# A change to a kernel

A Trainium2 kernel in Tile for eight cores. Each change is traced through the code before it is run; then its result is given, and at the end why.

## The inputs

From the reference program:

~~~python
kernel_name = 'mk_adj_preln_d2_adj_r2_fa68f9'
~~~

The reference program's inputs, by name, type and shape, before any split over the cores:

~~~text
x: bfloat16 [16, 512, 256]
adj: bfloat16 [512, 512]
L0_gnn_w_qkv: bfloat16 [256, 768]
L0_gnn_w_proj: bfloat16 [256, 256]
L0_gnn_b_proj: bfloat16 [256]
L0_gnn_ln_gamma: bfloat16 [256]
L0_gnn_ln_beta: bfloat16 [256]
L1_gnn_Wq: bfloat16 [256, 256]
L1_gnn_bq: bfloat16 [256]
L1_gnn_Wk: bfloat16 [256, 256]
L1_gnn_bk: bfloat16 [256]
L1_gnn_Wv: bfloat16 [256, 256]
L1_gnn_bv: bfloat16 [256]
L1_gnn_Wo: bfloat16 [256, 256]
L1_gnn_bo: bfloat16 [256]
~~~

## The kernel

This version passes the check below.

~~~python
import concourse.bass as bass
import concourse.tile as tile
from concourse import mybir
F32 = mybir.dt.float32
BF16 = mybir.dt.bfloat16
ALU = mybir.AluOpType
AF = mybir.ActivationFunctionType
SCALE = 32.0 ** -0.5
EPS = 1e-5
NEG = -1.0e9
def input_shard_spec():
    return {"x": (("core_a", "core_b", "hbm"), None, None)}
def mask_on_pe(l, b, hf, g, kp):
    return kp == 1 and g == 0
def kernel(tc, ins, outs):
    nc = tc.nc
    out = outs[0]
    with (
        tc.sbuf_pool(name="const", bufs=1) as cp,
        tc.sbuf_pool(name="work", bufs=2) as wp,
        tc.psum_pool(name="ps_s", bufs=2) as ps_s,
        tc.psum_pool(name="ps_o", bufs=2) as ps_o,
        tc.psum_pool(name="ps_m", bufs=2) as ps_m,
    ):
        xs = [cp.tile([128, 4, 256], BF16, name=f"x{b}") for b in range(2)]
        xv = [ins["x"][b].rearrange("(p t) d -> p t d", t=4) for b in range(2)]
        wqkv = cp.tile([128, 2, 768], BF16, name="wqkv")
        adj = cp.tile([128, 4, 512], BF16, name="adj")
        nc.sync.dma_start(out=xs[0][:, 0:2, :], in_=xv[0][:, 0:2, :])
        nc.scalar.dma_start(out=xs[0][:, 2:4, :], in_=xv[0][:, 2:4, :])
        nc.sync.dma_start(out=wqkv[:], in_=ins["L0_gnn_w_qkv"][:].rearrange("(c p) n -> p c n", p=128))
        nc.scalar.dma_start(out=adj[:], in_=ins["adj"][:].rearrange("(p t) d -> p t d", t=4))
        nc.sync.dma_start(out=xs[1][:], in_=xv[1])
        W = {}
        for n in ("L0_gnn_w_proj", "L1_gnn_Wq", "L1_gnn_Wk", "L1_gnn_Wv", "L1_gnn_Wo"):
            W[n] = cp.tile([128, 2, 256], BF16, name="w" + n)
        bc = {}
        for n in ("L0_gnn_b_proj", "L0_gnn_ln_gamma", "L0_gnn_ln_beta", "L1_gnn_bv", "L1_gnn_bo"):
            bc[n] = cp.tile([128, 256], BF16, name="b" + n)
        bcol, braw = {}, {}
        for n in ("L1_gnn_bq", "L1_gnn_bk"):
            braw[n] = cp.tile([128, 2], BF16, name="r" + n)
            bcol[n] = cp.tile([128, 2], F32, name="c" + n)
        def ldw(n):
            nc.sync.dma_start(out=W[n][:], in_=ins[n][:].rearrange("(c p) n -> p c n", p=128))
        def ldb(n):
            nc.sync.dma_start(out=bc[n][:], in_=ins[n][:].unsqueeze(0).broadcast_to([128, 256]))
        ldb("L0_gnn_ln_beta")
        ldw("L0_gnn_w_proj")
        ldb("L0_gnn_b_proj")
        ldb("L0_gnn_ln_gamma")
        for n in ("L1_gnn_Wq", "L1_gnn_Wk", "L1_gnn_Wv"):
            ldw(n)
        for n in ("L1_gnn_bq", "L1_gnn_bk"):
            nc.sync.dma_start(out=braw[n][:], in_=ins[n][:].rearrange("(c p) -> p c", p=128))
        ldb("L1_gnn_bv")
        ldw("L1_gnn_Wo")
        ldb("L1_gnn_bo")
        ident = cp.tile([128, 128], BF16, name="ident")
        nc.gpsimd.memset(ident[:], 0.0)
        nc.gpsimd.affine_select(out=ident[:], in_=ident[:], compare_op=ALU.not_equal, fill=1.0,
                                base=0, pattern=[[-1, 128]], channel_multiplier=1)
        mhalf = cp.tile([128, 4], F32, name="mhalf")
        nc.gpsimd.memset(mhalf[:], -0.5)
        vaug = {}
        for l in range(2):
            for b in range(2):
                vaug[l, b] = cp.tile([128, 4, 8, 33], BF16, name=f"vaug{l}{b}")
                nc.gpsimd.memset(vaug[l, b][:, :, :, 32:33], 1.0)
        for n in ("L1_gnn_bq", "L1_gnn_bk"):
            nc.gpsimd.tensor_copy(bcol[n][:], braw[n][:])
        maskT = cp.tile([128, 4, 512], BF16, name="maskT")
        maskB = cp.tile([128, 4, 512], BF16, name="maskB")
        def masks():
            for kt in range(4):
                mp = ps_m.tile([128, 4, 128], BF16, name="mp", tag="m")
                for t in range(4):
                    nc.tensor.transpose(mp[:, t, :], adj[:, t, :].rearrange("p (a k) -> p a k", k=4)[:, :, kt], ident[:])
                nc.vector.tensor_copy(maskT[:, kt, :], mp[:].rearrange("p t a -> p (t a)"))
                nc.gpsimd.tensor_scalar(maskB[:, kt, :], maskT[:, kt, :], -NEG, NEG, ALU.mult, ALU.add)
        def rstd_of(mv, tag, on_pool=True):
            n = 2
            ve = wp.tile([128, n], F32, name="ve" + tag, tag="ve")
            rstd = wp.tile([128, n], F32, name="rstd" + tag, tag="rstd", bufs=3)
            nc.gpsimd.tensor_scalar(ve[:], mv[:, :, 1], 1.0, EPS, ALU.mult, ALU.add)
            nc.gpsimd.tensor_tensor(rstd[:], ve[:], mhalf[:, 0:n], ALU.pow)
            nmr = wp.tile([128, n], F32, name="nmr" + tag, tag="nmr", bufs=3)
            nc.vector.scalar_tensor_tensor(nmr[:], mv[:, :, 0], -1.0, rstd[:], ALU.mult, ALU.mult)
            return rstd, nmr
        def stats(src, tag):
            mv = wp.tile([128, 2, 2], F32, name="mv" + tag, tag="mv", bufs=3)
            for t in range(2):
                st = wp.tile([128, 6], F32, name="st", tag="st", bufs=4)
                nc.vector.bn_stats(st[:], src[:, t, :])
                nc.vector.bn_aggr(mv[:, t, :], st[:])
            return mv
        class Pro:
            pass
        def pro_half(l, b, X, hf, pr):
            if hf == 0:
                pr.hT = wp.tile([128, 2, 512], BF16, name=f"hT{l}{b}", tag="hT")
            tag = f"{l}{b}{hf}"
            mv = stats(X, tag)
            rstd, nmr = rstd_of(mv, tag)
            h = wp.tile([128, 2, 256], BF16, name="h" + tag, tag="h", bufs=3)
            eng = nc.vector if (l == 0 and b == 0) else nc.gpsimd
            for t in range(2):
                eng.tensor_scalar(h[:, t, :], X[:, t, :], rstd[:, t:t + 1], nmr[:, t:t + 1], ALU.mult, ALU.add)
            hp = ps_m.tile([128, 2, 256], BF16, name="hp", tag="m")
            for t in range(2):
                for c in range(2):
                    nc.tensor.transpose(hp[:, c, t * 128:(t + 1) * 128], h[:, t, c * 128:(c + 1) * 128], ident[:])
            nc.vector.tensor_scalar(pr.hT[:, :, hf * 256:(hf + 1) * 256], hp[:], 0.0, None, ALU.max)
        def pro_v(l, b, hf, pr):
            va = vaug[l, b]
            vp = ps_m.tile([128, 2, 256], F32, name="vp", tag="m")
            for j in range(2):
                t = hf * 2 + j
                for c in range(2):
                    w = wqkv[:, c, 512:768] if l == 0 else W["L1_gnn_Wv"][:, c, :]
                    nc.tensor.matmul(vp[:, j, :], pr.hT[:, c, t * 128:(t + 1) * 128], w, start=(c == 0), stop=(c == 1))
            dst = va[:, 2 * hf:2 * hf + 2, :, 0:32]
            src = vp[:].rearrange("p t (h d) -> p t h d", d=32)
            if l == 0:
                nc.vector.tensor_copy(dst, src)
            else:
                bv = bc["L1_gnn_bv"][:].rearrange("p (h d) -> p h d", d=32).unsqueeze(1).broadcast_to([128, 2, 8, 32])
                nc.vector.tensor_tensor(dst, src, bv, ALU.add)
        def pro_qk(l, b, pr):
            pr.qT = wp.tile([128, 2, 512], BF16, name=f"qT{l}{b}", tag="qT")
            pr.kT = wp.tile([128, 2, 512], BF16, name=f"kT{l}{b}", tag="kT")
            for g in range(2):
                for dst, nm, off in ((pr.qT, "q", 0), (pr.kT, "k", 256)):
                    pp = ps_m.tile([128, 512], F32, name="pp", tag="m")
                    for c in range(2):
                        if l == 0:
                            w = wqkv[:, c, off + g * 128: off + (g + 1) * 128]
                        else:
                            w = W["L1_gnn_W" + nm][:, c, g * 128:(g + 1) * 128]
                        nc.tensor.matmul(pp[:], w, pr.hT[:, c, :], start=(c == 0), stop=(c == 1))
                    if l == 0:
                        if nm == "q":
                            nc.scalar.copy(dst[:, g, :], pp[:])
                        else:
                            nc.vector.tensor_copy(dst[:, g, :], pp[:])
                    else:
                        bia = bcol["L1_gnn_b" + nm][:, g:g + 1]
                        if nm == "q":
                            nc.scalar.activation(dst[:, g, :], pp[:], AF.Identity, bias=bia)
                        else:
                            nc.vector.tensor_scalar(dst[:, g, :], pp[:], bia, None, ALU.add)
        def attn_half(l, b, hf, pr):
            va = vaug[l, b]
            oT = wp.tile([128, 2, 256], BF16, name=f"oT{l}{b}{hf}", tag="oT")
            q0 = hf * 256
            for g in range(2):
                O = ps_o.tile([128, 2, 256], F32, name="O", tag="O")
                for kp in range(2):
                    pe_mask = mask_on_pe(l, b, hf, g, kp)
                    P = wp.tile([128, 4, 2, 256], BF16, name="P", tag="P", bufs=6)
                    mk = maskT[:, 2 * kp:2 * kp + 2, q0:q0 + 256]
                    for hp in range(2):
                        S = ps_s.tile([128, 2, 2, 256], F32, name="S", tag="S")
                        if pe_mask:
                            for j in range(2):
                                nc.tensor.matmul(S[:, j, :, :], ident[:], maskB[:, 2 * kp:2 * kp + 2, q0:q0 + 256],
                                                 start=True, stop=False, skip_group_check=True)
                        for k2 in range(2):
                            kt = kp * 2 + k2
                            for j in range(2):
                                h = hp * 2 + j
                                nc.tensor.matmul(S[:, j, k2, :], pr.kT[32 * h:32 * h + 32, g, kt * 128:(kt + 1) * 128],
                                                 pr.qT[32 * h:32 * h + 32, g, q0:q0 + 256],
                                                 start=(not pe_mask and k2 == 0), stop=True, skip_group_check=True)
                        nc.scalar.activation(P[:, 2 * hp:2 * hp + 2, :, :], S[:], AF.Exp, scale=SCALE)
                    if not pe_mask:
                        nc.vector.tensor_tensor(P[:, 0:3], P[:, 0:3], mk.unsqueeze(1).broadcast_to([128, 3, 2, 256]), ALU.mult)
                        nc.gpsimd.tensor_tensor(P[:, 3], P[:, 3], mk, ALU.mult)
                    for k2 in range(2):
                        kt = kp * 2 + k2
                        for h in range(4):
                            for j in range(2):
                                nc.tensor.matmul(O[:, j, h * 33:(h + 1) * 33], P[:, h, k2, j * 128:(j + 1) * 128],
                                                 va[:, kt, 4 * g + h, :],
                                                 start=(kp == 0 and k2 == 0 and j == 0 and h == 0),
                                                 stop=(kp == 1 and k2 == 1), skip_group_check=True)
                rz = wp.tile([128, 2, 4], F32, name="rz", tag="rz")
                Ov = O[:, :, 0:132].rearrange("p q (h d) -> p q h d", d=33)
                nc.vector.reciprocal(rz[:], Ov[:, :, :, 32])
                osb = wp.tile([128, 2, 128], BF16, name="osb", tag="osb")
                nc.vector.tensor_tensor(osb[:].rearrange("p q (h d) -> p q h d", d=32), Ov[:, :, :, 0:32],
                                        rz[:].unsqueeze(3).broadcast_to([128, 2, 4, 32]), ALU.mult)
                op = ps_m.tile([128, 256], BF16, name="op", tag="m")
                for j in range(2):
                    nc.tensor.transpose(op[:, j * 128:(j + 1) * 128], osb[:, j, :], ident[:])
                nc.vector.tensor_copy(oT[:, g, :], op[:])
            return oT
        def project(oT, w):
            pr = ps_m.tile([128, 2, 256], F32, name="pr", tag="m")
            for j in range(2):
                for c in range(2):
                    nc.tensor.matmul(pr[:, j, :], oT[:, c, j * 128:(j + 1) * 128], w[:, c, :], start=(c == 0), stop=(c == 1))
            return pr
        def b2(t):
            return t[:].unsqueeze(1).broadcast_to([128, 2, 256])
        xb, x1, x1b = {}, {}, {}
        def epi0(b, hf, oT):
            t0 = 2 * hf
            pr = project(oT, W["L0_gnn_w_proj"])
            o = wp.tile([128, 2, 256], F32, name=f"o{b}{hf}", tag="o")
            nc.vector.tensor_tensor(o[:], pr[:], b2(bc["L0_gnn_b_proj"]), ALU.add)
            mv = stats(o, f"e{b}{hf}")
            rstd, nmr = rstd_of(mv, f"e{b}{hf}")
            z = wp.tile([128, 2, 256], BF16, name=f"z{b}{hf}", tag="z")
            xo = wp.tile([128, 2, 256], F32, name=f"xo{b}{hf}", tag="xo")
            X1 = cp.tile([128, 2, 256], F32, name=f"x1_{b}{hf}")
            nc.gpsimd.tensor_tensor(xo[:], o[:], xb[b][:, t0:t0 + 2, :], ALU.add)
            for t in range(2):
                nc.gpsimd.tensor_scalar(z[:, t, :], o[:, t, :], rstd[:, t:t + 1], nmr[:, t:t + 1], ALU.mult, ALU.add)
            nc.vector.tensor_tensor(z[:], z[:], b2(bc["L0_gnn_ln_gamma"]), ALU.mult)
            nc.vector.tensor_tensor(X1[:], z[:], xo[:], ALU.add)
            return X1
        every = {(b, hf): cp.tile([128, 8, 512], BF16, name=f"every{b}{hf}") for b in range(2) for hf in range(2)}
        outv = out[:].rearrange("(r b) (p t) d -> b p r (t d)", b=2, t=4)
        def epi1(b, hf, oT):
            pr = project(oT, W["L1_gnn_Wo"])
            fin = wp.tile([128, 2, 256], BF16, name=f"fin{b}{hf}", tag="fin")
            nc.vector.tensor_tensor(fin[:], pr[:], x1b[b, hf][:], ALU.add)
            ev = every[b, hf]
            with tc.collective(replica_groups=[list(range(8))], shared_outs=[ev[:]], sems=1) as cc:
                (recv,) = cc.sems
                inc = cc.remote_dma_broadcast_einops(ev[:], fin[:].rearrange("p t d -> p (t d)"), remote_sem=recv, repeat="R p f -> S p R f")
                cc.wait_inc(recv, inc, acquire=[ev[:]])
            nc.sync.dma_start(out=outv[b][:, :, hf * 512:(hf + 1) * 512], in_=ev[:])
        def make_xb(b):
            xb[b] = cp.tile([128, 4, 256], F32, name=f"xb{b}")
            nc.gpsimd.tensor_tensor(xb[b][:], xs[b][:], bc["L0_gnn_ln_beta"][:].unsqueeze(1).broadcast_to([128, 4, 256]), ALU.add)
        def make_x1b(b, hf):
            x1b[b, hf] = cp.tile([128, 2, 256], F32, name=f"x1b{b}{hf}")
            nc.gpsimd.tensor_tensor(x1b[b, hf][:], x1[b, hf][:], b2(bc["L1_gnn_bo"]), ALU.add)
        pros = {(l, b): Pro() for l in range(2) for b in range(2)}
        def pro0(b):
            for hf in range(2):
                pro_half(0, b, xs[b][:, 2 * hf:2 * hf + 2, :], hf, pros[0, b])
            pro_qk(0, b, pros[0, b])
            for hf in range(2):
                pro_v(0, b, hf, pros[0, b])
        def layer0(b):
            for hf in range(2):
                oT = attn_half(0, b, hf, pros[0, b])
                x1[b, hf] = epi0(b, hf, oT)
                pro_half(1, b, x1[b, hf], hf, pros[1, b])
                pro_v(1, b, hf, pros[1, b])
            pro_qk(1, b, pros[1, b])
        pro0(0)
        masks()
        make_xb(0)
        make_xb(1)
        pro0(1)
        layer0(0)
        layer0(1)
        for b in range(2):
            for hf in range(2):
                make_x1b(b, hf)
        for b in range(2):
            for hf in range(2):
                oT = attn_half(1, b, hf, pros[1, b])
                epi1(b, hf, oT)
~~~

## The check

Each version is built for the chip and then run in the instruction-level simulator with its race detector on. The run must end, and the outputs must be finite and agree with the reference within bounds. A version can fail by a data race, a semaphore race, a deadlock, NaN or inf, wrong values, a read of memory that it has not written, or a refusal by the build. The simulator fills memory that was never written with NaN and refuses most reads of bytes that still belong to an earlier tile. Tile gives a tile its slot at its first write; tiles of one tag take their slots in the order in which the code first writes them, while other ready work may be reordered; a deadlock over slots is found when the kernel is built.

## Change 1, to the kernel above

~~~diff
--- before.py
+++ after.py
@@ -3,15 +3,30 @@
 from concourse import mybir
 F32 = mybir.dt.float32
 BF16 = mybir.dt.bfloat16
+NEG = -1.0e9
 ALU = mybir.AluOpType
 AF = mybir.ActivationFunctionType
 SCALE = 32.0 ** -0.5
 EPS = 1e-5
-NEG = -1.0e9
+LAG = 3
 def input_shard_spec():
     return {"x": (("core_a", "core_b", "hbm"), None, None)}
-def mask_on_pe(l, b, hf, g, kp):
-    return kp == 1 and g == 0
+def unit_list():
+    us = []
+    for l in range(2):
+        for b in range(2):
+            for hf in range(2):
+                if (l, b, hf) == (0, 0, 0):
+                    us += [(l, b, hf, g, kp, hp) for kp in range(2) for g in range(2) for hp in range(2)]
+                else:
+                    us += [(l, b, hf, g, kp, hp) for g in range(2) for kp in range(2) for hp in range(2)]
+    return us
+def mask_engine(l, b, hf, i):
+    if l == 0:
+        return "VGVEGVVG"[i]
+    if (b, hf) == (1, 1):
+        return "VGVVGVVV"[i]
+    return "VGVVGVVG"[i]
 def kernel(tc, ins, outs):
     nc = tc.nc
     out = outs[0]
@@ -21,7 +36,9 @@
         tc.psum_pool(name="ps_s", bufs=2) as ps_s,
         tc.psum_pool(name="ps_o", bufs=2) as ps_o,
         tc.psum_pool(name="ps_m", bufs=2) as ps_m,
+        tc.manual_schedule(engines={mybir.EngineType.PE}),
     ):
+        nc.scalar.preload_act_table_set("natural_log_exp_and_others")
         xs = [cp.tile([128, 4, 256], BF16, name=f"x{b}") for b in range(2)]
         xv = [ins["x"][b].rearrange("(p t) d -> p t d", t=4) for b in range(2)]
         wqkv = cp.tile([128, 2, 768], BF16, name="wqkv")
@@ -35,10 +52,10 @@
         for n in ("L0_gnn_w_proj", "L1_gnn_Wq", "L1_gnn_Wk", "L1_gnn_Wv", "L1_gnn_Wo"):
             W[n] = cp.tile([128, 2, 256], BF16, name="w" + n)
         bc = {}
-        for n in ("L0_gnn_b_proj", "L0_gnn_ln_gamma", "L0_gnn_ln_beta", "L1_gnn_bv", "L1_gnn_bo"):
+        for n in ("L0_gnn_b_proj", "L0_gnn_ln_gamma", "L0_gnn_ln_beta", "L1_gnn_bo"):
             bc[n] = cp.tile([128, 256], BF16, name="b" + n)
         bcol, braw = {}, {}
-        for n in ("L1_gnn_bq", "L1_gnn_bk"):
+        for n in ("L1_gnn_bq", "L1_gnn_bk", "L1_gnn_bv"):
             braw[n] = cp.tile([128, 2], BF16, name="r" + n)
             bcol[n] = cp.tile([128, 2], F32, name="c" + n)
         def ldw(n):
@@ -49,220 +66,315 @@
         ldw("L0_gnn_w_proj")
         ldb("L0_gnn_b_proj")
         ldb("L0_gnn_ln_gamma")
-        for n in ("L1_gnn_Wq", "L1_gnn_Wk", "L1_gnn_Wv"):
+        for n in ("L1_gnn_Wv", "L1_gnn_Wk", "L1_gnn_Wq"):
             ldw(n)
-        for n in ("L1_gnn_bq", "L1_gnn_bk"):
+        for n in ("L1_gnn_bq", "L1_gnn_bk", "L1_gnn_bv"):
             nc.sync.dma_start(out=braw[n][:], in_=ins[n][:].rearrange("(c p) -> p c", p=128))
-        ldb("L1_gnn_bv")
         ldw("L1_gnn_Wo")
         ldb("L1_gnn_bo")
         ident = cp.tile([128, 128], BF16, name="ident")
         nc.gpsimd.memset(ident[:], 0.0)
         nc.gpsimd.affine_select(out=ident[:], in_=ident[:], compare_op=ALU.not_equal, fill=1.0,
                                 base=0, pattern=[[-1, 128]], channel_multiplier=1)
-        mhalf = cp.tile([128, 4], F32, name="mhalf")
-        nc.gpsimd.memset(mhalf[:], -0.5)
+        epsc = cp.tile([128, 1], F32, name="epsc")
+        nc.gpsimd.memset(epsc[:], EPS)
+        inv = cp.tile([128, 128], BF16, name="inv")
+        nc.gpsimd.memset(inv[:], 1.0 / 128.0)
         vaug = {}
         for l in range(2):
             for b in range(2):
                 vaug[l, b] = cp.tile([128, 4, 8, 33], BF16, name=f"vaug{l}{b}")
                 nc.gpsimd.memset(vaug[l, b][:, :, :, 32:33], 1.0)
-        for n in ("L1_gnn_bq", "L1_gnn_bk"):
-            nc.gpsimd.tensor_copy(bcol[n][:], braw[n][:])
         maskT = cp.tile([128, 4, 512], BF16, name="maskT")
         maskB = cp.tile([128, 4, 512], BF16, name="maskB")
-        def masks():
+        def masks(hf):
             for kt in range(4):
-                mp = ps_m.tile([128, 4, 128], BF16, name="mp", tag="m")
-                for t in range(4):
-                    nc.tensor.transpose(mp[:, t, :], adj[:, t, :].rearrange("p (a k) -> p a k", k=4)[:, :, kt], ident[:])
-                nc.vector.tensor_copy(maskT[:, kt, :], mp[:].rearrange("p t a -> p (t a)"))
-                nc.gpsimd.tensor_scalar(maskB[:, kt, :], maskT[:, kt, :], -NEG, NEG, ALU.mult, ALU.add)
-        def rstd_of(mv, tag, on_pool=True):
-            n = 2
-            ve = wp.tile([128, n], F32, name="ve" + tag, tag="ve")
-            rstd = wp.tile([128, n], F32, name="rstd" + tag, tag="rstd", bufs=3)
-            nc.gpsimd.tensor_scalar(ve[:], mv[:, :, 1], 1.0, EPS, ALU.mult, ALU.add)
-            nc.gpsimd.tensor_tensor(rstd[:], ve[:], mhalf[:, 0:n], ALU.pow)
-            nmr = wp.tile([128, n], F32, name="nmr" + tag, tag="nmr", bufs=3)
-            nc.vector.scalar_tensor_tensor(nmr[:], mv[:, :, 0], -1.0, rstd[:], ALU.mult, ALU.mult)
-            return rstd, nmr
-        def stats(src, tag):
-            mv = wp.tile([128, 2, 2], F32, name="mv" + tag, tag="mv", bufs=3)
+                mp = ps_m.tile([128, 2, 128], BF16, name="mp", tag="m")
+                for j in range(2):
+                    t = 2 * hf + j
+                    nc.tensor.transpose(mp[:, j, :], adj[:, t, :].rearrange("p (a k) -> p a k", k=4)[:, :, kt], ident[:])
+                nc.vector.tensor_scalar(maskT[:, kt, hf * 256:(hf + 1) * 256],
+                                        mp[:].rearrange("p t a -> p (t a)"), 0.0, None, ALU.not_equal)
+                nc.gpsimd.tensor_scalar(maskB[:, kt, hf * 256:(hf + 1) * 256], maskT[:, kt, hf * 256:(hf + 1) * 256],
+                                        -NEG, NEG, ALU.mult, ALU.add)
+                if kt % 2 == 1:
+                    yield 0
+        def ln_stats(src, tag):
+            mv = wp.tile([128, 2, 2], F32, name="mv" + tag, tag="mv", bufs=4)
             for t in range(2):
                 st = wp.tile([128, 6], F32, name="st", tag="st", bufs=4)
                 nc.vector.bn_stats(st[:], src[:, t, :])
                 nc.vector.bn_aggr(mv[:, t, :], st[:])
-            return mv
+            rstd = wp.tile([128, 2], F32, name="rstd" + tag, tag="rstd", bufs=4)
+            nc.scalar.activation(rstd[:], mv[:, :, 1], AF.Ln, bias=epsc[:])
+            nc.scalar.activation(rstd[:], rstd[:], AF.Exp, scale=-0.5)
+            return mv, rstd
         class Pro:
             pass
-        def pro_half(l, b, X, hf, pr):
-            if hf == 0:
-                pr.hT = wp.tile([128, 2, 512], BF16, name=f"hT{l}{b}", tag="hT")
-            tag = f"{l}{b}{hf}"
-            mv = stats(X, tag)
-            rstd, nmr = rstd_of(mv, tag)
-            h = wp.tile([128, 2, 256], BF16, name="h" + tag, tag="h", bufs=3)
+        pros = {(l, b): Pro() for l in range(2) for b in range(2)}
+        for l in range(2):
+            for b in range(2):
+                pr = pros[l, b]
+                pr.done = set()
+                pr.h = {}
+                pr.hT = cp.tile([128, 2, 512], BF16, name=f"hT{l}{b}")
+                pr.qk = cp.tile([128, 2, 2, 512], BF16, name=f"qk{l}{b}")
+        def pro_h(l, b, hf, X):
+            pr = pros[l, b]
+            mv, rstd = ln_stats(X, f"{l}{b}{hf}")
+            h = wp.tile([128, 2, 256], BF16, name=f"h{l}{b}{hf}", tag="h", bufs=3)
             eng = nc.vector if (l == 0 and b == 0) else nc.gpsimd
             for t in range(2):
-                eng.tensor_scalar(h[:, t, :], X[:, t, :], rstd[:, t:t + 1], nmr[:, t:t + 1], ALU.mult, ALU.add)
+                eng.tensor_scalar(h[:, t, :], X[:, t, :], mv[:, t, 0:1], rstd[:, t:t + 1], ALU.subtract, ALU.mult)
+            pr.h[hf] = h
+        def pro_hT(l, b, hf):
+            pr = pros[l, b]
             hp = ps_m.tile([128, 2, 256], BF16, name="hp", tag="m")
             for t in range(2):
                 for c in range(2):
-                    nc.tensor.transpose(hp[:, c, t * 128:(t + 1) * 128], h[:, t, c * 128:(c + 1) * 128], ident[:])
+                    nc.tensor.transpose(hp[:, c, t * 128:(t + 1) * 128], pr.h[hf][:, t, c * 128:(c + 1) * 128], ident[:])
             nc.vector.tensor_scalar(pr.hT[:, :, hf * 256:(hf + 1) * 256], hp[:], 0.0, None, ALU.max)
-        def pro_v(l, b, hf, pr):
-            va = vaug[l, b]
+        def pro_qk(l, b, hf, g):
+            pr = pros[l, b]
+            pr.done.add(("qk", hf, g))
+            pp = ps_m.tile([128, 2, 256], F32, name="pp", tag="m")
+            for i, nm in enumerate("qk"):
+                for c in range(2):
+                    if l == 0:
+                        w = wqkv[:, c, i * 256 + g * 128: i * 256 + (g + 1) * 128]
+                    else:
+                        w = W["L1_gnn_W" + nm][:, c, g * 128:(g + 1) * 128]
+                    nc.tensor.matmul(pp[:, i, :], w, pr.hT[:, c, hf * 256:(hf + 1) * 256], start=(c == 0), stop=(c == 1))
+            dst = pr.qk[:, :, g, hf * 256:(hf + 1) * 256]
+            if l == 0 and b == 0:
+                nc.scalar.copy(dst[:, 0], pp[:, 0, :])
+                nc.vector.tensor_copy(dst[:, 1], pp[:, 1, :])
+            elif l == 0:
+                nc.vector.tensor_copy(dst, pp[:])
+            else:
+                for i, nm in enumerate("qk"):
+                    nc.vector.tensor_scalar(dst[:, i], pp[:, i, :], bcol["L1_gnn_b" + nm][:, g:g + 1], None, ALU.add)
+        def pro_v(l, b, hf):
+            pr = pros[l, b]
+            pr.done.add(("v", hf))
             vp = ps_m.tile([128, 2, 256], F32, name="vp", tag="m")
             for j in range(2):
                 t = hf * 2 + j
                 for c in range(2):
                     w = wqkv[:, c, 512:768] if l == 0 else W["L1_gnn_Wv"][:, c, :]
                     nc.tensor.matmul(vp[:, j, :], pr.hT[:, c, t * 128:(t + 1) * 128], w, start=(c == 0), stop=(c == 1))
-            dst = va[:, 2 * hf:2 * hf + 2, :, 0:32]
+            dst = vaug[l, b][:, 2 * hf:2 * hf + 2, :, 0:32]
             src = vp[:].rearrange("p t (h d) -> p t h d", d=32)
             if l == 0:
                 nc.vector.tensor_copy(dst, src)
             else:
-                bv = bc["L1_gnn_bv"][:].rearrange("p (h d) -> p h d", d=32).unsqueeze(1).broadcast_to([128, 2, 8, 32])
-                nc.vector.tensor_tensor(dst, src, bv, ALU.add)
-        def pro_qk(l, b, pr):
-            pr.qT = wp.tile([128, 2, 512], BF16, name=f"qT{l}{b}", tag="qT")
-            pr.kT = wp.tile([128, 2, 512], BF16, name=f"kT{l}{b}", tag="kT")
+                nc.scalar.copy(dst, src)
+        def pro_rest(l, b, hf):
+            pro_hT(l, b, hf)
+            yield 1
             for g in range(2):
-                for dst, nm, off in ((pr.qT, "q", 0), (pr.kT, "k", 256)):
-                    pp = ps_m.tile([128, 512], F32, name="pp", tag="m")
-                    for c in range(2):
-                        if l == 0:
-                            w = wqkv[:, c, off + g * 128: off + (g + 1) * 128]
-                        else:
-                            w = W["L1_gnn_W" + nm][:, c, g * 128:(g + 1) * 128]
-                        nc.tensor.matmul(pp[:], w, pr.hT[:, c, :], start=(c == 0), stop=(c == 1))
-                    if l == 0:
-                        if nm == "q":
-                            nc.scalar.copy(dst[:, g, :], pp[:])
-                        else:
-                            nc.vector.tensor_copy(dst[:, g, :], pp[:])
-                    else:
-                        bia = bcol["L1_gnn_b" + nm][:, g:g + 1]
-                        if nm == "q":
-                            nc.scalar.activation(dst[:, g, :], pp[:], AF.Identity, bias=bia)
-                        else:
-                            nc.vector.tensor_scalar(dst[:, g, :], pp[:], bia, None, ALU.add)
-        def attn_half(l, b, hf, pr):
-            va = vaug[l, b]
-            oT = wp.tile([128, 2, 256], BF16, name=f"oT{l}{b}{hf}", tag="oT")
+                pro_qk(l, b, hf, g)
+                yield 0
+            pro_v(l, b, hf)
+            yield 0
+        def project(oT, w, brow):
+            pr = ps_m.tile([128, 2, 256], F32, name="pr", tag="m")
+            for j in range(2):
+                nc.tensor.matmul(pr[:, j, :], inv[:], brow, start=True, stop=False)
+                for c in range(2):
+                    nc.tensor.matmul(pr[:, j, :], oT[:, c, j * 128:(j + 1) * 128], w[:, c, :], start=False, stop=(c == 1))
+            return pr
+        def b2(t):
+            return t[:].unsqueeze(1).broadcast_to([128, 2, 256])
+        xb, x1 = {}, {}
+        crow = cp.tile([128, 256], BF16, name="crow")
+        bvb = cp.tile([128, 2, 128], BF16, name="bvb")
+        def make_crow():
+            for n in ("L1_gnn_bq", "L1_gnn_bk", "L1_gnn_bv"):
+                nc.gpsimd.tensor_copy(bcol[n][:], braw[n][:])
+            for c in range(2):
+                nc.gpsimd.tensor_scalar(bvb[:, c, :], inv[:], 128.0, bcol["L1_gnn_bv"][:, c:c + 1], ALU.mult, ALU.mult)
+            yield 2
+            pc = ps_m.tile([128, 256], F32, name="pc", tag="m")
+            for c in range(2):
+                nc.tensor.matmul(pc[:], bvb[:, c, :], W["L1_gnn_Wo"][:, c, :], start=(c == 0), stop=(c == 1))
+            nc.vector.tensor_tensor(crow[:], pc[:], bc["L1_gnn_bo"][:], ALU.add)
+            yield 0
+        def make_xb(b):
+            xb[b] = cp.tile([128, 4, 256], F32, name=f"xb{b}")
+            nc.gpsimd.tensor_tensor(xb[b][:], xs[b][:], bc["L0_gnn_ln_beta"][:].unsqueeze(1).broadcast_to([128, 4, 256]), ALU.add)
+        every = {(b, hf): cp.tile([128, 8, 512], BF16, name=f"every{b}{hf}") for b in range(2) for hf in range(2)}
+        outv = out[:].rearrange("(r b) (p t) d -> b p r (t d)", b=2, t=4)
+        def emit_scores(u, e):
+            l, b, hf, g, kp, hp = u
+            qk = pros[l, b].qk
             q0 = hf * 256
-            for g in range(2):
-                O = ps_o.tile([128, 2, 256], F32, name="O", tag="O")
-                for kp in range(2):
-                    pe_mask = mask_on_pe(l, b, hf, g, kp)
-                    P = wp.tile([128, 4, 2, 256], BF16, name="P", tag="P", bufs=6)
-                    mk = maskT[:, 2 * kp:2 * kp + 2, q0:q0 + 256]
-                    for hp in range(2):
-                        S = ps_s.tile([128, 2, 2, 256], F32, name="S", tag="S")
-                        if pe_mask:
-                            for j in range(2):
-                                nc.tensor.matmul(S[:, j, :, :], ident[:], maskB[:, 2 * kp:2 * kp + 2, q0:q0 + 256],
-                                                 start=True, stop=False, skip_group_check=True)
-                        for k2 in range(2):
-                            kt = kp * 2 + k2
-                            for j in range(2):
-                                h = hp * 2 + j
-                                nc.tensor.matmul(S[:, j, k2, :], pr.kT[32 * h:32 * h + 32, g, kt * 128:(kt + 1) * 128],
-                                                 pr.qT[32 * h:32 * h + 32, g, q0:q0 + 256],
-                                                 start=(not pe_mask and k2 == 0), stop=True, skip_group_check=True)
-                        nc.scalar.activation(P[:, 2 * hp:2 * hp + 2, :, :], S[:], AF.Exp, scale=SCALE)
-                    if not pe_mask:
-                        nc.vector.tensor_tensor(P[:, 0:3], P[:, 0:3], mk.unsqueeze(1).broadcast_to([128, 3, 2, 256]), ALU.mult)
-                        nc.gpsimd.tensor_tensor(P[:, 3], P[:, 3], mk, ALU.mult)
-                    for k2 in range(2):
-                        kt = kp * 2 + k2
-                        for h in range(4):
-                            for j in range(2):
-                                nc.tensor.matmul(O[:, j, h * 33:(h + 1) * 33], P[:, h, k2, j * 128:(j + 1) * 128],
-                                                 va[:, kt, 4 * g + h, :],
-                                                 start=(kp == 0 and k2 == 0 and j == 0 and h == 0),
-                                                 stop=(kp == 1 and k2 == 1), skip_group_check=True)
+            S = ps_s.tile([128, 2, 2, 256], F32, name="S", tag="S")
+            if e == "E":
+                for j in range(2):
+                    nc.tensor.matmul(S[:, j, :, :], ident[:], maskB[:, 2 * kp:2 * kp + 2, q0:q0 + 256],
+                                     start=True, stop=False, skip_group_check=True)
+            for k2 in range(2):
+                kt = kp * 2 + k2
+                for j in range(2):
+                    h = hp * 2 + j
+                    nc.tensor.matmul(S[:, j, k2, :], qk[32 * h:32 * h + 32, 1, g, kt * 128:(kt + 1) * 128],
+                                     qk[32 * h:32 * h + 32, 0, g, q0:q0 + 256],
+                                     start=(e != "E" and k2 == 0), stop=True, skip_group_check=True)
+            P = wp.tile([128, 2, 2, 256], BF16, name="P", tag="P", bufs=8)
+            nc.scalar.activation(P[:], S[:], AF.Exp, scale=SCALE)
+            return P
+        def emit_mask(u, P, e):
+            l, b, hf, g, kp, hp = u
+            mk = maskT[:, 2 * kp:2 * kp + 2, hf * 256:(hf + 1) * 256]
+            eng = nc.vector if e == "V" else nc.gpsimd
+            eng.tensor_tensor(P[:], P[:], mk.unsqueeze(1).broadcast_to([128, 2, 2, 256]), ALU.mult)
+        Ot, left, oTs = {}, {}, {}
+        def emit_pv(u, P):
+            l, b, hf, g, kp, hp = u
+            key = (l, b, hf, g)
+            first = key not in Ot
+            if first:
+                Ot[key] = ps_o.tile([128, 2, 256], F32, name="O", tag="O")
+                left[key] = 4
+            O = Ot[key]
+            left[key] -= 1
+            for k2 in range(2):
+                kt = kp * 2 + k2
+                for jh in range(2):
+                    h = hp * 2 + jh
+                    for j in range(2):
+                        nc.tensor.matmul(O[:, j, h * 33:(h + 1) * 33], P[:, jh, k2, j * 128:(j + 1) * 128],
+                                         vaug[l, b][:, kt, 4 * g + h, :],
+                                         start=(first and k2 == 0 and jh == 0 and j == 0),
+                                         stop=(left[key] == 0 and k2 == 1), skip_group_check=True)
+            if left[key] == 0:
                 rz = wp.tile([128, 2, 4], F32, name="rz", tag="rz")
                 Ov = O[:, :, 0:132].rearrange("p q (h d) -> p q h d", d=33)
                 nc.vector.reciprocal(rz[:], Ov[:, :, :, 32])
-                osb = wp.tile([128, 2, 128], BF16, name="osb", tag="osb")
+                osb = wp.tile([128, 2, 128], BF16, name="osb", tag="osb", bufs=3)
                 nc.vector.tensor_tensor(osb[:].rearrange("p q (h d) -> p q h d", d=32), Ov[:, :, :, 0:32],
                                         rz[:].unsqueeze(3).broadcast_to([128, 2, 4, 32]), ALU.mult)
-                op = ps_m.tile([128, 256], BF16, name="op", tag="m")
-                for j in range(2):
-                    nc.tensor.transpose(op[:, j * 128:(j + 1) * 128], osb[:, j, :], ident[:])
-                nc.vector.tensor_copy(oT[:, g, :], op[:])
-            return oT
-        def project(oT, w):
-            pr = ps_m.tile([128, 2, 256], F32, name="pr", tag="m")
+                return finish_g(key, osb)
+            return None
+        def finish_g(key, osb):
+            l, b, hf, g = key
+            yield 1
+            op = ps_m.tile([128, 256], BF16, name="op", tag="m")
             for j in range(2):
-                for c in range(2):
-                    nc.tensor.matmul(pr[:, j, :], oT[:, c, j * 128:(j + 1) * 128], w[:, c, :], start=(c == 0), stop=(c == 1))
-            return pr
-        def b2(t):
-            return t[:].unsqueeze(1).broadcast_to([128, 2, 256])
-        xb, x1, x1b = {}, {}, {}
+                nc.tensor.transpose(op[:, j * 128:(j + 1) * 128], osb[:, j, :], ident[:])
+            if (l, b, hf) not in oTs:
+                oTs[l, b, hf] = wp.tile([128, 2, 256], BF16, name=f"oT{l}{b}{hf}", tag="oT")
+                fin = False
+            else:
+                fin = True
+            oT = oTs[l, b, hf]
+            nc.vector.tensor_copy(oT[:, g, :], op[:])
+            yield 1
+            if fin:
+                if l == 0:
+                    yield from epi0(b, hf, oT)
+                else:
+                    yield from epi1(b, hf, oT)
         def epi0(b, hf, oT):
             t0 = 2 * hf
-            pr = project(oT, W["L0_gnn_w_proj"])
-            o = wp.tile([128, 2, 256], F32, name=f"o{b}{hf}", tag="o")
-            nc.vector.tensor_tensor(o[:], pr[:], b2(bc["L0_gnn_b_proj"]), ALU.add)
-            mv = stats(o, f"e{b}{hf}")
-            rstd, nmr = rstd_of(mv, f"e{b}{hf}")
+            pr = project(oT, W["L0_gnn_w_proj"], bc["L0_gnn_b_proj"][:])
+            mv, rstd = ln_stats(pr, f"e{b}{hf}")
+            xo = wp.tile([128, 2, 256], F32, name=f"xo{b}{hf}", tag="xo")
+            nc.vector.tensor_tensor(xo[:], pr[:], xb[b][:, t0:t0 + 2, :], ALU.add)
+            nmr = wp.tile([128, 2], F32, name="nmr", tag="nmr")
+            nc.vector.scalar_tensor_tensor(nmr[:], mv[:, :, 0], -1.0, rstd[:], ALU.mult, ALU.mult)
             z = wp.tile([128, 2, 256], BF16, name=f"z{b}{hf}", tag="z")
-            xo = wp.tile([128, 2, 256], F32, name=f"xo{b}{hf}", tag="xo")
+            for t in range(2):
+                nc.scalar.activation(z[:, t, :], pr[:, t, :], AF.Identity, bias=nmr[:, t:t + 1], scale=rstd[:, t:t + 1])
+            nc.vector.tensor_tensor(z[:], z[:], b2(bc["L0_gnn_ln_gamma"]), ALU.mult)
             X1 = cp.tile([128, 2, 256], F32, name=f"x1_{b}{hf}")
-            nc.gpsimd.tensor_tensor(xo[:], o[:], xb[b][:, t0:t0 + 2, :], ALU.add)
-            for t in range(2):
-                nc.gpsimd.tensor_scalar(z[:, t, :], o[:, t, :], rstd[:, t:t + 1], nmr[:, t:t + 1], ALU.mult, ALU.add)
-            nc.vector.tensor_tensor(z[:], z[:], b2(bc["L0_gnn_ln_gamma"]), ALU.mult)
-            nc.vector.tensor_tensor(X1[:], z[:], xo[:], ALU.add)
-            return X1
-        every = {(b, hf): cp.tile([128, 8, 512], BF16, name=f"every{b}{hf}") for b in range(2) for hf in range(2)}
-        outv = out[:].rearrange("(r b) (p t) d -> b p r (t d)", b=2, t=4)
+            nc.gpsimd.tensor_tensor(X1[:], z[:], xo[:], ALU.add)
+            x1[b, hf] = X1
+            pro_h(1, b, hf, X1)
+            add(pro_rest(1, b, hf), now[0] + 7, 32 + 16 * b)
+            yield 0
         def epi1(b, hf, oT):
-            pr = project(oT, W["L1_gnn_Wo"])
+            pr = project(oT, W["L1_gnn_Wo"], crow[:])
             fin = wp.tile([128, 2, 256], BF16, name=f"fin{b}{hf}", tag="fin")
-            nc.vector.tensor_tensor(fin[:], pr[:], x1b[b, hf][:], ALU.add)
+            nc.vector.tensor_tensor(fin[:], pr[:], x1[b, hf][:], ALU.add)
             ev = every[b, hf]
             with tc.collective(replica_groups=[list(range(8))], shared_outs=[ev[:]], sems=1) as cc:
                 (recv,) = cc.sems
                 inc = cc.remote_dma_broadcast_einops(ev[:], fin[:].rearrange("p t d -> p (t d)"), remote_sem=recv, repeat="R p f -> S p R f")
                 cc.wait_inc(recv, inc, acquire=[ev[:]])
             nc.sync.dma_start(out=outv[b][:, :, hf * 512:(hf + 1) * 512], in_=ev[:])
-        def make_xb(b):
-            xb[b] = cp.tile([128, 4, 256], F32, name=f"xb{b}")
-            nc.gpsimd.tensor_tensor(xb[b][:], xs[b][:], bc["L0_gnn_ln_beta"][:].unsqueeze(1).broadcast_to([128, 4, 256]), ALU.add)
-        def make_x1b(b, hf):
-            x1b[b, hf] = cp.tile([128, 2, 256], F32, name=f"x1b{b}{hf}")
-            nc.gpsimd.tensor_tensor(x1b[b, hf][:], x1[b, hf][:], b2(bc["L1_gnn_bo"]), ALU.add)
-        pros = {(l, b): Pro() for l in range(2) for b in range(2)}
-        def pro0(b):
+            yield 0
+        active = []
+        now = [0]
+        def add(gen, at, deadline):
+            active.append([at, gen, deadline])
+        def run_fillers(slot, n):
+            while n > 0:
+                ready = [e for e in active if e[0] <= slot]
+                if not ready:
+                    return
+                e = min(ready, key=lambda e: e[2])
+                try:
+                    e[0] = slot + next(e[1])
+                except StopIteration:
+                    active.remove(e)
+                    continue
+                n -= 1
+        def force(done, what, slot):
+            while what not in done:
+                e = min(active, key=lambda e: e[2])
+                print("forced", what, "at", slot)
+                try:
+                    e[0] = slot + next(e[1])
+                except StopIteration:
+                    active.remove(e)
+        def pro0b1():
             for hf in range(2):
-                pro_half(0, b, xs[b][:, 2 * hf:2 * hf + 2, :], hf, pros[0, b])
-            pro_qk(0, b, pros[0, b])
-            for hf in range(2):
-                pro_v(0, b, hf, pros[0, b])
-        def layer0(b):
-            for hf in range(2):
-                oT = attn_half(0, b, hf, pros[0, b])
-                x1[b, hf] = epi0(b, hf, oT)
-                pro_half(1, b, x1[b, hf], hf, pros[1, b])
-                pro_v(1, b, hf, pros[1, b])
-            pro_qk(1, b, pros[1, b])
-        pro0(0)
-        masks()
-        make_xb(0)
-        make_xb(1)
-        pro0(1)
-        layer0(0)
-        layer0(1)
+                pro_h(0, 1, hf, xs[1][:, 2 * hf:2 * hf + 2, :])
+                yield 3
+                yield from pro_rest(0, 1, hf)
+        def seq(*gens):
+            for g in gens:
+                yield from g
+        def one(f, *a):
+            f(*a)
+            yield 0
+        for hf in range(2):
+            pro_h(0, 0, hf, xs[0][:, 2 * hf:2 * hf + 2, :])
+            pro_hT(0, 0, hf)
+            if hf == 0:
+                pro_qk(0, 0, 0, 0)
+                pro_qk(0, 0, 0, 1)
         for b in range(2):
-            for hf in range(2):
-                make_x1b(b, hf)
-        for b in range(2):
-            for hf in range(2):
-                oT = attn_half(1, b, hf, pros[1, b])
-                epi1(b, hf, oT)
+            make_xb(b)
+        add(seq(masks(0), one(pro_v, 0, 0, 0), one(pro_qk, 0, 0, 1, 0), one(pro_qk, 0, 0, 1, 1),
+                one(pro_v, 0, 0, 1), masks(1), make_crow()), 0, 0)
+        add(pro0b1(), 6, 16)
+        units = unit_list()
+        Ps = {}
+        for s in range(len(units) + LAG):
+            now[0] = s
+            if s < len(units):
+                u = units[s]
+                pr = pros[u[0], u[1]]
+                for hf in {u[2], u[4]}:
+                    force(pr.done, ("qk", hf, u[3]), s)
+                e = mask_engine(u[0], u[1], u[2], s % 8)
+                Ps[s] = emit_scores(u, e)
+            if s == 0:
+                run_fillers(s, 3)
+            if s >= LAG:
+                u2 = units[s - LAG]
+                force(pros[u2[0], u2[1]].done, ("v", u2[4]), s)
+                gen = emit_pv(units[s - LAG], Ps.pop(s - LAG))
+                if gen is not None:
+                    d = next(gen)
+                    add(gen, s + d, -1)
+            run_fillers(s, 1 if s >= 4 else 2)
+            if s < len(units) and e != "E":
+                emit_mask(u, Ps[s], e)
+        s = len(units) + LAG
+        while active:
+            s += 1
+            run_fillers(s, 8)
~~~

### Trace

1. Hunks in order.
 - Header: `LAG = 3`, `unit_list`, `mask_engine` replace `mask_on_pe`.
 - Context: `tc.manual_schedule` on PE, an ACT table preload.
 - Constants: `bv` becomes a column (`braw`, `bcol`), weight load order changes, `epsc` and `inv` replace `mhalf`.
 - `masks(hf)`: a generator; half-width `mp`, `not_equal` into `maskT`.
 - `ln_stats`: rstd by Ln and Exp on ACT; tags mv and rstd with 4 slots.
 - Prologue: `hT` and `qk` become const tiles per (l, b), split by half.
 - `project`: gains a bias matmul through `inv`; new `crow`, `bvb`.
 - Attention: `emit_scores`, `emit_mask`, `emit_pv`, `finish_g`; P is [128,2,2,256] with 8 slots.
 - Driver: `run_fillers`, `force`, and a loop over 64 units plus 3.

2. PSUM space. S is 2·2·256·4 = 4096 bytes, two banks, times 2 slots = 4. O is 2048 bytes times 2 = 2 banks. Tag m has its largest tile at 2048 bytes, times 2 = 2 banks. The total is 8 of 8. New SBUF is chiefly `hT` 8 KiB and `qk` 16 KiB, with old `hT`, `qT`, `kT` slots removed; it stays far below the limit.

3. First trips of the driver. Before the loop, both halves of `hT00` and qk half 0 for g 0 and 1 are emitted. At s=0, u=(0,0,0,0,0,0): `force` wants ("qk",0,0), which is present; mask engine "V". `run_fillers(0, 3)` takes masks kt 0–1, masks kt 2–3, then `pro_v(0,0,0)`. `run_fillers(s, 2)` takes qk half 1 for g 0 and 1. Only then does `emit_mask` read `maskT` kt 0–1 at columns 0:256, so its writer precedes it. At s=1 come `pro_v(0,0,1)` and masks(1) kt 0–1; at s=2 masks(1) kt 2–3 and the Pool part of `make_crow`.

4. Does an "E" unit read `maskB` before it is written? In layer 0, "VGVEGVVG" has E at i=3. For s=3 the unit is kp=0, g=1, hp=1, hf=0; `maskB` half 0 was emitted at s=0. For s=11 it is g=0, kp=1, hp=1, hf=1, emitted by s=2. The arithmetic, 1e9·m − 1e9, gives 0 or −1e9. E units skip `emit_mask`; all others get it once, on a full [128,2,2,256] P.

5. Accumulation in S and O. Without E, each j has its own bank and `start` is set at k2==0, so k2=1 lands on clear bits and overwrites. With E, the ident matmul covers all 512 columns with start, and both k2 matmuls add. For O, `start=(first and k2 == 0 and jh == 0 and j == 0)` occurs once per key. In the first half the order is kp-major, so keys g=0 and g=1 are open together. Do they share a bank? Each O fills a whole bank and there are two slots. The Trainium skill's PSUM page says a `first_mm` clears only its own bank, so neither group harms the other.

6. O slots under fixed PE order. Key g=0 gets units 0, 1, 4, 5 and closes at s=8; g=1 gets 2, 3, 6, 7 and closes at s=10. The third O starts at s=11 (unit 8) and needs the g=0 slot, whose readers `reciprocal` and the `osb` multiply depend only on earlier PE work. No cycle.

7. Other slots. P lives from s to s+3: 4 live of 8. `h` has 3: h(0,1,0) is allocated at s=6 and transposed about s=10; h(1,0,0) comes from `epi0` at s=12 and waits until at least 19; h(0,1,1) comes about s=17; h(1,0,1) about s=20. Could a fourth `h` block PE? Its only PE consumer is its own `pro_hT`, emitted later than the transposes that free the slot, so a late slot delays it without a cycle. `osb` has 3 slots with at most about two pending; `oT` is released by `project` before a third is written.

8. Can `force` find `active` empty or starve? At s=18, unit (0,1,0,0,1,0) wants half 1, while pro0b1 (deadline 16) is waiting after its `yield 3`; `force` ignores the ready time and advances it through `pro_hT` and `pro_qk`. For s=48, the last layer-0 unit 31 has its PV at s=34 and its `epi0` about s=36, which adds `pro_rest(1,1,1)`. So a source exists each time. Skipping the ready slot only adds waits.

9. The tail. Units end at 64; PV runs through s=66. The `while active` loop raises s until every generator ends, so all four `epi1` broadcasts and output stores are emitted. `e` in the main loop is not overwritten, because the helpers' `e` is local to them.

10. Arithmetic of new biases. `inv` holds 1/128, exact in bf16; 128 equal rows of `brow` sum to b. `bvb` is inv·128·bv, so `pc` = bv·Wo in every row, and adding `bo` gives `crow`. Does dropping bv from V keep the result? The normalised weights sum to one, so bv passes unchanged through attention to Wo. `pc`'s readers of `bcol` follow the Pool copies in code order; `crow` is written at about s=4, long before `epi1`.

11. Layer norm. exp(−0.5·ln(var+EPS)) equals the old power. `h` is (x−mean)·rstd. In `epi0`, z = rstd·pr + nmr, times gamma, plus pr + x + beta: the old formula. ScalarE and VectorE both read the `pr` bank; a same-bank overlap would be a collision, but Tile serialises two engines on a bank. The in-place Exp on `rstd` is a same-engine read after write, covered by Tile's semaphores.

12. Operand rules. Pool ops touch only `P`, `maskT`, `maskB`, `h`, `X1`, `bvb`, `xb`, `bcol`: all SBUF. PSUM writes come only from PE. Each DVE instruction has at most one PSUM tensor (`pr` with `xb` or `x1`, `pc` with `bo`, `O` with `rz`). `mp` holds 256 bf16 elements in even runs, as transposes need. Two-pointer `tensor_scalar` uses float32 for both scalars.

13. Weighing. No fault was followed to a failure. The riskiest new access is the early read of `maskT`/`maskB` and half-1 `qk`; it is closed by `run_fillers(s, 3)` at s=0 and by `force`. What remains uncertain is the fixed PE order against slots, where no cycle was found. The forecast is a pass.

Verdict before the run: it passes the check (chance of passing: 83 in 100).

### Result

The version passed the check.

## Why change 1 passed

A near version read memory that it had not written, or went out of bounds:

~~~text
concourse.bass_interp.WorkerFailure: Worker process crashed during simulation: 1 (exit code 1), 2 (exit code 1), 3 (exit code 1), 4 (exit code 1), 5 (exit code 1), 6 (exit code 1), 7 (exit code 1)
Worker 1 raised RuntimeError: Attempt to read data for sbuf tensor maskT_164 (id: 32) accessed memory that's uninitialized
(The other workers' errors are in this exception's `raised`, and on stderr.)
~~~

From that version to this one (the hunks that bear on the fault; 7 others are left out):

~~~diff
--- before.py
+++ after.py
@@ -338,23 +350,29 @@
             make_xb(b)
         add(seq(masks(0), one(pro_v, 0, 0, 0), one(pro_qk, 0, 0, 1, 0), one(pro_qk, 0, 0, 1, 1),
-                one(pro_v, 0, 0, 1), masks(1), make_crow()), 0)
-        add(pro0b1(), 6)
+                one(pro_v, 0, 0, 1), masks(1), make_crow()), 0, 0)
+        add(pro0b1(), 6, 16)
         units = unit_list()
         Ps = {}
         for s in range(len(units) + LAG):
+            now[0] = s
             if s < len(units):
                 u = units[s]
+                pr = pros[u[0], u[1]]
+                for hf in {u[2], u[4]}:
+                    force(pr.done, ("qk", hf, u[3]), s)
                 e = mask_engine(u[0], u[1], u[2], s % 8)
                 Ps[s] = emit_scores(u, e)
-                if e != "E":
-                    emit_mask(u, Ps[s], e)
             if s == 0:
                 run_fillers(s, 3)
             if s >= LAG:
+                u2 = units[s - LAG]
+                force(pros[u2[0], u2[1]].done, ("v", u2[4]), s)
                 gen = emit_pv(units[s - LAG], Ps.pop(s - LAG))
                 if gen is not None:
                     d = next(gen)
-                    active.insert(0, [s + d, gen])
+                    add(gen, s + d, -1)
             run_fillers(s, 1 if s >= 4 else 2)
+            if s < len(units) and e != "E":
+                emit_mask(u, Ps[s], e)
         s = len(units) + LAG
         while active:
~~~

The place where it could most easily have broken is the first mask multiply. At s=0 the unit is `(0,0,0,0,0,0)` with mask engine "V", so `emit_mask` reads `maskT` for kt 0–1, columns 0:256. Their only writer is `masks(0)`, a filler that nothing runs before the loop.

In this version `run_fillers(s, 3)` at s=0 emits both steps of `masks(0)`, and `emit_mask(u, Ps[s], e)` stands last in the trip. The write therefore precedes the read in code order, and Tile can order the pair.

The near version called `emit_mask` directly after `emit_scores`, ahead of `run_fillers(s, 3)`. The read had no earlier writer to wait for. Its message names `maskT_164` as uninitialized, which fits that move; it names no instruction, but the printed lines put the s=0 read ahead of every filler, and so ahead of every writer of `maskT`.

The deciding rule comes from the code and the message: a read emitted before its writer gets no dependency on it. The starting kernel was protected by `masks()` being called before `layer0(0)`. `masks(1)` is emitted by s=2, ahead of its first use at s=8, and `force` supplies late `qk` and `v`.

The trace in hindsight. The forecast was right. Step 3 decided it: its recounted order at s=0 puts kt 0–3 of `masks(0)` before `emit_mask`. Step 12 is false in its list: "Pool ops touch only `P`, `maskT`, `maskB`, `h`, `X1`, `bvb`, `xb`, `bcol`". Among others, Pool also reads `z` and `xo` for `X1`, `mv` and `rstd` for `h`, `braw` for `bcol`, `xs` and `bc` for `xb`, and writes `ident`, `inv`, `epsc` and `vaug`. All are SBUF tiles, so its conclusion stands. The slot counts of steps 6 and 7 and the forced trip at s=18 recount correctly. The pass settles the doubt in step 13 about the fixed PE order against slots, for the build and simulator; no chip was run.

To carry over. When writers become fillers that a driver loop emits lazily, run its first trip by hand and check that each mask read is emitted after the filler that writes it.
